# A change to a kernel

A Trainium2 kernel in raw Bass. Each change is traced through the code before it is run; then its result is given, and at the end why.

## The inputs

From the reference program:

~~~python
kernel_name = 'mk_cond_resid_d4_seqx_r2_8e0f27'
~~~

The reference program's inputs, by name, type and shape:

~~~text
x: float32 [4, 1024, 512]
cond_1024: float32 [4, 512]
L0_cond_Wx: float32 [512, 512]
L0_cond_Wh: float32 [512, 512]
L0_cond_b: float32 [512]
L1_cond_conv_b: float32 [512]
L1_cond_Wp: float32 [512, 128]
L1_cond_bp: float32 [128]
L1_cond_Ws: float32 [512, 64]
L1_cond_bs: float32 [64]
L1_cond_A_log: float32 [64]
L1_cond_dt_log: float32 [64]
L1_cond_Wo: float32 [64, 512]
L1_cond_bo: float32 [512]
L2_cond_Wx: float32 [512, 2048]
L2_cond_Wh: float32 [512, 2048]
L2_cond_b: float32 [2048]
L3_cond_base_layer: float32 [512, 512]
L3_cond_w1: float32 [512, 512]
L3_cond_b1: float32 [512]
L3_cond_w2: float32 [512, 8192]
L3_cond_b2: float32 [8192]
L3_cond_ln_g: float32 [512]
L3_cond_ln_b: float32 [512]
~~~

## The kernel

This version passes the check below. Parts that the changes do not touch are left out, as marked.

~~~python
import numpy as np
import concourse.bass as bass
from concourse import mybir
from contextlib import ExitStack
F32 = mybir.dt.float32
F16 = mybir.dt.float16
U32 = mybir.dt.uint32
ALU = mybir.AluOpType
ACT = mybir.ActivationFunctionType
AX = mybir.AxisListType
RMAX = bass.bass_isa.ReduceOp.max
P = 128
NB, T, D = 4, 1024, 512
CT = 32
NCH = T // CT
TOK = NB * CT
KB = D // P
QC = 32
NQ = P // QC
G = 4
GB = G * KB
NS = 64
TAPS = 4
RANK = 8
LN_EPS = 1e-5
H_SCALE = 4096.0
R_SCALE = 8192.0
NH = 2
HB = KB // NH
HG = G * HB
HW = HG * QC
RW = KB * QC
LO = 16
XS = 2 * LO
PIECES = [(a, a + 4) for a in range(0, CT, 4)]
W2C = 2048
W2G = 2 * D * RANK // W2C
W2N = W2G * KB
WQ = W2C // NQ
DP = WQ // RANK
W2BUFS = 3
VROWS = 56
XT_STEP = 4
HALO_STEP = 14
OUT_STEPS = [5, 11, 28, 29]
OUT_FREE_STEP = 8
SSM_MMS = [("u", TAPS - 1, b) for b in range(KB)] + [(c, k, b) for c in "BC" for k in range(TAPS) for b in range(KB)]
SSM_CUTS = [0, 9, 18, 27, 36]
EXP_STEP = 2
SERIES_STEP = 3
CT_STEP = 5
L0_STEPS = [6, 7, 8, 10]
X1_STEP = 6
WO_STEP = 9
X2_STEP = 10
HOLD_STEPS = [30, 31]
HS = CT * NB // 2
HT = HS // 2
LOG1P = (1.9999999998028126, 0.66666679307440023, 0.39998690902876916, 0.28620722106320493, 0.21393250697162652, 0.24413067815745709)
ARRIVE_STEP = 20
L2_STEP = 12
W1_STEP = 9
GELU_STEP = 10
W2_STEPS = [11, 12, 13, 14, 15, 16, 17, 18, 19, 20, 21, 23, 24, 25, 27, 28]
LMAX_STEP = 7
LMAX_W = 1024
LMAX_N = KB * G * D // LMAX_W
LSCALE_STEP = LMAX_STEP + LMAX_N
LSPLIT_STEP = LSCALE_STEP + 3
H0_STEPS = [LSPLIT_STEP + G * (k + 1) for k in range(KB)]
WPK_STEP = 3
CB_STEP = 5
AB_EXP_STEP = 1
SSM_PREP_STEP = AB_EXP_STEP + 1
EXP_TABLE_STEP = GELU_STEP + 2
GATE_SCALE_STEP = CT - 2
BASE_STEP = CT + 4
LAYER_STEPS = [CT + s for s in [5, 10, 11, 11] + list(range(12, 28)) + [28] * 3 + [29] * 3 + [30] * 3 + [31] * 3]
LAYER_W = D // 2
LAYER_ALT = 6
FIRST_HOLD = 6
assert len(LAYER_STEPS) == NB * KB * D // LAYER_W and len(W2_STEPS) == W2N
def chunk_work(i):
    return dict(rnn=0 <= i < NCH, l0=i >= 0 and i + 1 < NCH, l0_after=i >= 0 and i + 2 < NCH, mid=1 <= i <= NCH,
                lstm=2 <= i <= NCH + 1, out=3 <= i <= NCH + 2)
FIRST_FULL, LAST_FULL = 4, NCH - 3
assert (LAST_FULL + 1 - FIRST_FULL) % 2 == 0
HEAD = list(range(0, FIRST_FULL))
TAIL = list(range(LAST_FULL + 1, NCH + 3))
def resid_stack_kernel(nc, x, cond, l0_Wx, l0_Wh, l0_b, conv_b, Wp, bp, Ws, bs, A_log, dt_log, Wo, bo,
                       l2_Wx, l2_Wh, l2_b, base, w1, b1, w2, b2, ln_g, ln_b, out):
    ctx = ExitStack()
    with ctx:
        def sb(name, shape, dt=F32):
            return ctx.enter_context(nc.sbuf_tensor(name, shape, dt))
        def pb(name):
            return ctx.enter_context(nc.psum_tensor(name, [P, 512], F32))
        def sem(name):
            return ctx.enter_context(nc.semaphore(name))
        stage = sb("stage", [P, 3 * 2048])
        def reuse(at):
            return stage[:, at * KB * TOK:(at + 1) * KB * TOK]
# ... lines 103 to 117 left out
        b_BC = sb("ssm_bias", [P, 2])
# ... lines 119 to 123 left out
        spt = sb("softplus_A_dt", [P, 2])
# ... lines 125 to 135 left out
        def hidden(v):
            return v.rearrange("p (b t n) -> p b t n", b=KB, t=CT)
        HALO = TAPS - 1
# ... lines 139 to 152 left out
        tr = [[sb(f"lstm_sums_{h}{e}", [P, HG, XS + NB]) for e in range(2)] for h in range(NH)]
        gate = [sb(f"lstm_gates_2c{h}", [P, G + 1, HB * NB]) for h in range(NH)]
        cell = [t[:, G, :] for t in gate]
        prod = [sb(f"lstm_ig_fc{h}", [P, 2, HB * NB]) for h in range(NH)]
        o_s = [sb(f"lstm_o_scaled{h}", [P, HB * NB]) for h in range(NH)]
        tc = [sb(f"lstm_tanh_c{h}", [P, HB * NB]) for h in range(NH)]
        zabs, zmax, ez, den, rden, sr, qr, bt, ct, drive, pol_a, pol_b, st_ = [
            stage[:, 3 * 512 + HS * q:3 * 512 + HS * (q + 1)] for q in range(13)]
        wpk = stage[:, 6 * 512:10 * 512].rearrange("p (k b c) -> p k b c", k=TAPS, b=KB)
        wo2 = stage[:, 10 * 512:11 * 512]
        y = stage[:, 11 * 512:11 * 512 + TOK].rearrange("p (t n) -> p t n", n=NB)
        states = st_.rearrange("p (t n) -> p t n", n=2)
        st0 = sb("state0", [P, 2])
        spw = sb("softplus_work", [P, 9, 2])
        whl32 = wxl
        xl_flat = [t[:, :, :, :].rearrange("p t g n -> p (t g n)") for t in xl]
        w1s = xl_flat[1].rearrange("p (k n) -> p k n", k=KB)
        w2s = [layer[:, q, :, :].rearrange("p k d -> p (k d)") for q in range(W2BUFS)]
        whr32 = layer[:, W2BUFS - 1, :, :]
        xw = xl_flat[0].rearrange("p (e r a d) -> p e r a d", e=2, r=RANK, d=DP)
        xab = sb("x_a", [RANK, NB, D])
        b2q = xl_flat[1].rearrange("p (g n) -> p g n", g=W2G)
        xbb = xl_flat[1][0:RANK, :].rearrange("p (n d) -> p n d", n=NB)
# ... lines 176 to 181 left out
        psL0, psL1, psR, psOut, psX, psS, psA, psB = [pb(n) for n in
            ("ps_lstm0", "ps_lstm1", "ps_rnn", "ps_out", "ps_x", "ps_ssm", "ps_lstm_in_a", "ps_lstm_in_b")]
        psL = (psL0, psL1)
        arg_r = psR[:, RW:RW + KB * NB].rearrange("p (g n) -> p g n", n=NB)
        arg = [psL0[:, HW + h * HG * NB:HW + (h + 1) * HG * NB].rearrange("p (g n) -> p g n", n=NB) for h in range(NH)]
        psI = (psA, psB)
        def layer_bank(v):
            return psX if v >= LAYER_ALT and v % 2 else psOut
        d_rnnw, d_rnnx, d_x0, d_rows, d_crow, d_lstmw, d_w1, d_wx, d_ssm, d_xab, d_base, d_b2 = [sem(n) for n in
            ("d_rnnw", "d_rnnx", "d_x0", "d_rows", "d_crow", "d_lstmw", "d_w1", "d_wx", "d_ssm", "d_xab", "d_base", "d_b2")]
        d_w2 = [sem(f"d_w2_{q}") for q in range(W2BUFS)]
        q_id, q_vec, q_cleared = [sem(n) for n in ("q_id", "vec_chain", "cleared")]
        (rows_mm, x0_mm, x0_t, xr0_mm, rmax, rmax_all, r_scaled, r_hi, r_split, rnn_h0_mm, ln_var, ln_std, ln_rows, ln_mm, ln_t,
         w1_mm, hm_t, hm_ready, w2_mm, xw_raw, xw_ready, lmax_s, lmax_all, l_scaled, l_src, l_hi, l_split, lstm_h0_mm, ab_exp,
         ssm_consts, layer_mm, layer_ready, wpk_ready, cb_mm, cb_ready, lmax_row, lmax_top) = [sem(n) for n in (
# ... lines 197 to 215 left out
        def rows(w):
            return w.rearrange("(k p) n -> p k n", p=P)
        def pipeline(eng, body):
            for i in range(NCH + 3):
                body(i, i % 2, i, chunk_work(i), chunk_work(i - 1))
        def next_chunk(eng, name):
            eng.wait_ge(go[name], 1)
            eng.sem_clear(go[name])
        @block.sync
        def _(sp):
            x_v = x.rearrange("n (i t) d -> i n t d", t=CT)
            out_v = out.rearrange("n (i t) d -> i n t d", t=CT)
            def load_w2(q):
                g, k = q // KB, q % KB
                sp.dma_start(w2s[q % W2BUFS], w2[P * k:P * (k + 1), W2C * g:W2C * (g + 1)]).then_inc(d_w2[q % W2BUFS], 16)
# ... lines 231 to 236 left out
            for h in range(2):
                sp.dma_start(wo2[NS * h:NS * (h + 1), :], Wo[:, :]).then_inc(d_ssm, 16)
            sp.dma_start(whl32[:, :, :], rows(l2_Wh)).then_inc(d_lstmw, 16)
            sp.dma_start(w1s, rows(w1)).then_inc(d_w1, 16)
            for q in range(W2BUFS - 1):
                load_w2(q)
            def body(i, par, known, w, p):
                S, S_last = sets[par], sets[1 - par]
                if known == 1:
                    sp.wait_ge(l_split, NH * KB * G)
                    sp.wait_ge(lstm_h0_mm, KB)
                    sp.dma_start(wxl[:, :, :], rows(l2_Wx)).then_inc(d_wx, 16)
                if w["l0_after"]:
                    sp.wait_ge(S["xT_mm"], 1)
                    sp.dma_start(xrow[:, :], x_v[i + 2]).then_inc(S["next_x_arrived"], 16)
                if known == 0:
                    sp.wait_ge(r_split, KB)
                    sp.wait_ge(rnn_h0_mm, 1)
                    sp.wait_ge(w1_mm, 1)
                    for q in range(NQ):
                        sp.dma_start(b2q[QC * q:QC * q + NB, :, :],
                                     b2.rearrange("(g q n) -> q g n", q=NQ, n=WQ)[q:q + 1].to_broadcast([NB, W2G, WQ])).then_inc(d_b2, 16)
                    for q in range(W2BUFS - 1, W2N):
                        if q >= W2BUFS:
                            sp.wait_ge(w2_mm, q - W2BUFS + 1)
                        load_w2(q)
                    sp.dma_start(baseI, rows(base)).then_inc(d_base, 16)
                    for e, dst in ((0, xab[:, :, :]), (1, xbb)):
                        sp.wait_ge(xw_ready, W2G // 2 * (e + 1))
                        for q in range(NQ):
                            for n in range(NB):
                                sp.dma_start(dst[:, n, :].rearrange("r (a q d) -> r a q d", q=NQ, d=DP)[:, :, q, :],
                                             xw[QC * q + n:QC * q + n + 1, e, :, :, :]).then_inc(d_xab, 16)
                if p["out"]:
                    sp.wait_ge(S_last["out_stored"], 16 * NB)
                sp.wait_ge(arrive, 4)
                sp.sem_clear(set_range[1 - par])
                sp.sem_clear(arrive)
                for e in go.values():
                    sp.sem_inc(e, 1)
                if w["out"]:
                    sp.wait_ge(S["out_ready"], 1)
                    for n in range(NB):
                        sp.dma_start(out_v[i - 3, n], orow[CT * n:CT * (n + 1), :]).then_inc(S["out_stored"], 16)
# ... lines 281 to 283 left out
        def _(pool):
            nc.gpsimd.memset(ident[:, :], 0.0).then_inc(q_id, 1)
            pool.wait_ge(q_id, 1)
            nc.gpsimd.affine_select(out=ident[:, :], in_=ident[:, :], compare_op=ALU.not_equal, fill=1.0, base=0,
                                    pattern=[[-1, P]], channel_multiplier=1).then_inc(q_id, 1)
            pool.wait_ge(q_id, 2)
            nc.gpsimd.memset(y, 0.0).then_inc(q_id, 1)
            pool.wait_ge(q_id, 3)
            pool.wait_ge(rmax, 1)
            nc.gpsimd.partition_all_reduce(wmaxa[:, 0:1], wmax[:, 0:1], P, RMAX).then_inc(rmax_all, 1)
            def body(_i, par, known, w, p):
                S, S_last = sets[par], sets[1 - par]
                n = [0]
                def step(ins):
                    n[0] += 1
                    ins.then_inc(S["pool_done"], 1)
                    pool.wait_ge(S["pool_done"], n[0])
                Q = nc.gpsimd
                def fill(s):
                    for h in range(NH):
                        if s >= 2:
                            pool.wait_ge(S[f"lstm_summed{h}"], s - 1)
                        elif p["lstm"]:
                            pool.wait_ge(S_last[f"lstm_summed{h}"], CT - 1 + s)
                        Q.tensor_copy(tr[h][s % 2][:, :, XS:XS + NB],
                                      xl[par][:, s, h * HG:(h + 1) * HG, :]).then_inc(S[f"lstm_in_ready{h}"], 1)
                def fill_rnn(s):
                    if s >= 2:
                        pool.wait_ge(S["rnn_summed"], s - 1)
                    else:
                        if p["rnn"]:
                            pool.wait_ge(S_last["rnn_summed"], CT - 1 + s)
                        if s == 0 and p["l0"]:
                            pool.wait_ge(S_last["l0_ready"], KB)
                        if s == 0 and known == 0:
                            pool.wait_ge(x0_t, 1 + KB)
                    Q.tensor_copy(tr_r[s % 2][:, :, XS:XS + NB], xr[par][:, :, s, :]).then_inc(S["rnn_x_filled"], 1)
                def x1_piece(a, z, par=par, S=S):
                    pool.wait_ge(S["rnn_tanh"], z)
                    Q.tensor_tensor(x1T[par][:, :, HALO + a:HALO + z, :], xT[par][:, :, a:z, :], hr[:, :, a:z, :], ALU.add
                                    ).then_inc(S["x1_ready"], 1)
                def x3_piece(a, z, par=par, S=S):
                    for h in range(NH):
                        pool.wait_ge(S[f"lstm_h_ready{h}"], z)
                    Q.tensor_tensor(x3s[par][:, :, a:z, :], x2s[par][:, :, a:z, :], hl[:, :, a:z, :], ALU.add
                                    ).then_inc(S["x3_ready"], 1)
# ... lines 330 to 369 left out
        def _(act):
# ... lines 371 to 379 left out
            act.dma_start(vrow[52:56, :], row(ln_b, P)).then_inc(d_rows, 16)
            act.dma_start(nrow[0:2, :], row(bp, NS)).then_inc(d_rows, 16)
            act.dma_start(nrow[2:3, :], row(bs, NS)).then_inc(d_rows, 16)
            act.dma_start(nrow[3:4, :], row(A_log, NS)).then_inc(d_rows, 16)
            act.dma_start(nrow[4:5, :], row(dt_log, NS)).then_inc(d_rows, 16)
            act.wait_ge(ln_var, 1)
            nc.scalar.activation(stat[:, 3:4], stat[:, 2:3], ACT.Sqrt).then_inc(ln_std, 1)
            act.wait_ge(x0_mm, 1)
            nc.scalar.activation(xT[0].rearrange("p b t n -> p b n t"),
                                 psX[:, :].rearrange("p (b n t) -> p b n t", b=KB, n=NB), ACT.Identity).then_inc(x0_t, 1)
            act.dma_start(xrow[:, :], x.rearrange("n (i t) d -> i n t d", t=CT)[1]).then_inc(x_arrived, 16)
            nc.scalar.activation(stat[:, 6:7], stat[:, 2:3], ACT.Tanh).then_inc(ln_std, 1)
            act.wait_ge(r_scaled, 1)
            for k in range(KB):
                nc.scalar.activation(whr[:, k, 0, :, :].rearrange("p j (b c) -> p j b c", b=KB),
                                     whr32[:, k, :].rearrange("p (b j c) -> p j b c", b=KB, c=QC),
                                     ACT.Identity, scale=wscale[:, 0:1]).then_inc(r_hi, 1)
            act.wait_ge(r_scaled, 2)
            for m in range(KB):
                act.wait_ge(xr0_mm, m // 2 + 1)
                nc.scalar.activation(xr[0][:, m, :, :], (psA, psB)[m // 2][:, TOK * m:TOK * (m + 1)].rearrange("p (t n) -> p t n", n=NB),
                                     ACT.Identity, bias=b_rsc[:, m:m + 1], scale=xscale_r[:, :]).then_inc(x0_t, 1)
            gate_scale = act.alloc_register("gate_scale")
            rnn_scale = act.alloc_register("rnn_scale")
            act.reg_load(rnn_scale, unscale[0:1, 0:1].bitcast(U32))
            A = nc.scalar
            def body(_i, par, known, w, p):
                S, S_last = sets[par], sets[1 - par]
                def hidden_layer():
                    act.wait_ge(hm_t, 1)
                    for m in range(KB):
                        A.activation(hmT[:, m, 0:NB], hm_arg[:, m, 0:NB], ACT.Gelu, bias=b1T[:, m:m + 1]).then_inc(hm_ready, 1)
                def low_rank_rows(g):
                    act.wait_ge(w2_mm, KB * (g + 1))
                    A.activation(xw[:, g // (W2G // 2), :, g % (W2G // 2), :],
                                 (psB, psOut)[g % 2][:, 0:WQ].rearrange("p (d r) -> p r d", r=RANK), ACT.Copy).then_inc(xw_raw, 1)
                def lstm_weights(u):
                    k, g = u // G, u % G
                    src = whl32[:, k, g * D:(g + 1) * D]
                    if u == 0:
                        act.wait_ge(l_scaled, 1)
                    A.activation(src, src, ACT.Identity, scale=lgate[:, g // (G - 1):g // (G - 1) + 1]).then_inc(l_src, 1)
                    act.wait_ge(l_src, u + 1)
                    for h in range(NH):
                        A.activation(whl[:, k, h, 0, :, g * HB * QC:(g + 1) * HB * QC].rearrange("p j (b c) -> p j b c", b=HB),
                                     src.rearrange("p (h b j c) -> p h j b c", h=NH, b=HB, j=NQ)[:, h], ACT.Copy).then_inc(l_hi, 1)
                def gates(h, s):
                    act.wait_ge(S[f"lstm_summed{h}"], s + 1)
                    A.activation(gate[h][:, 0:G, :].rearrange("p g q -> p (g q)"), psL0[:, HW + h * HG * NB:HW + (h + 1) * HG * NB],
                                 ACT.Tanh, scale=gate_scale).then_inc(S[f"lstm_gated{h}"], 1)
                def out_gate(h, s):
                    act.wait_ge(S[f"lstm_gated{h}"], s + 1)
                    A.activation(o_s[h][:, :], gate[h][:, 2, :], ACT.Copy, scale=H_SCALE, bias=H_SCALE)
                def tanh_cell(h, s):
                    act.wait_ge(S[f"lstm_cell{h}"], s + 1)
                    A.activation(tc[h][:, :], cell[h], ACT.Tanh, scale=0.5).then_inc(S[f"lstm_tanhc{h}"], 1)
                for s in range(CT):
                    if w["lstm"]:
                        gates(0, s)
                        out_gate(0, s)
                        gates(1, s)
                        tanh_cell(0, s)
# ... lines 442 to 445 left out
                    if w["rnn"]:
                        act.wait_ge(S["rnn_summed"], s + 1)
                        A.activation(hr[:, :, s, :], arg_r, ACT.Tanh, scale=rnn_scale).then_inc(S["rnn_tanh"], 1)
                    if s == ARRIVE_STEP:
                        act.sem_inc(arrive, 1)
                    if known in (0, 1) and LSPLIT_STEP <= CT * known + s < LSPLIT_STEP + KB * G:
                        lstm_weights(CT * known + s - LSPLIT_STEP)
                    if known == 0:
# ... lines 454 to 457 left out
                        if WPK_STEP <= s < WPK_STEP + TAPS * KB // 2:
                            if s == WPK_STEP:
                                act.wait_ge(d_ssm, 16 * 4)
                            for u in range(2 * (s - WPK_STEP), 2 * (s - WPK_STEP + 1)):
                                k, b = u // KB, u % KB
                                A.activation(wpk[:, k, b, :], wp[:, b, :], ACT.Copy, scale=condT[:, b, k:k + 1]).then_inc(wpk_ready, 1)
                        if s == AB_EXP_STEP:
                            A.activation(spw[:, 0, :], ab, ACT.Abs).then_inc(ab_exp, 1)
                            act.wait_ge(ab_exp, 1)
                            A.activation(spw[:, 1, :], spw[:, 0, :], ACT.Exp, scale=-1.0).then_inc(ab_exp, 1)
                        if s == EXP_TABLE_STEP:
                            A.activation(spw[:, 8, :], spw[:, 0, :], ACT.Exp, scale=-1.0)
                        if s == GATE_SCALE_STEP:
                            act.reg_load(gate_scale, unscale[0:1, 1:2].bitcast(U32))
                    if w["l0"]:
# ... lines 473 to 477 left out
                        if s - 1 in L0_STEPS:
                            m = L0_STEPS.index(s - 1)
                            act.wait_ge(S["l0_mm"], m + 1)
                            A.activation(xr[1 - par][:, m, :, :],
                                         (psA, psX if known == 0 else psB)[m % 2][:, TOK * m:TOK * (m + 1)].rearrange("p (t n) -> p t n", n=NB),
                                         ACT.Identity, bias=b_rsc[:, m:m + 1], scale=xscale_r[:, :]).then_inc(S["l0_ready"], 1)
                    if w["mid"]:
                        if s == EXP_STEP:
                            act.wait_ge(S["b_mm"], 1)
                            A.activation(zabs, psS[:, 0:HS], ACT.Abs, bias=b_BC[:, 0:1]).then_inc(S["act_done"], 1)
                            act.wait_ge(S["act_done"], 1)
                            A.activation(ez, zabs, ACT.Exp, scale=-1.0).then_inc(S["exp_ready"], 1)
                        if s == EXP_STEP + 1:
                            A.activation(zmax, psS[:, 0:HS], ACT.Relu, bias=b_BC[:, 0:1]).then_inc(S["exp_ready"], 1)
                        if s == CT_STEP:
                            act.wait_ge(S["c_mm"], 1)
                            A.activation(ct, psB[:, 0:HS], ACT.Tanh, bias=b_BC[:, 1:2]).then_inc(S["ct_ready"], 1)
                        if X2_STEP <= s < X2_STEP + 2:
                            act.wait_ge(S["wo_mm"], 1)
                            for b in range(2 * (s - X2_STEP), 2 * (s - X2_STEP + 1)):
                                A.activation(x2[:, b, :, :], psX[:, TOK * b:TOK * (b + 1)].rearrange("p (t n) -> p t n", n=NB),
                                             ACT.Identity, bias=b_out[:, b:b + 1]).then_inc(S["x2_ready"], 1)
                        if s == X2_STEP + 2:
                            act.wait_ge(S["x2_ready"], KB)
# ... lines 502 to 504 left out
                        if L2_STEP < s <= L2_STEP + GB:
# ... lines 506 to 509 left out
                            A.activation(xl[1 - par][:, :, h * HG + g * HB + hb, :],
                                         psI[b % 2][:, TOK * b:TOK * (b + 1)].rearrange("p (t n) -> p t n", n=NB), ACT.Identity,
                                         bias=b_lsc[:, h, g, hb:hb + 1],
                                         scale=xscale[:, g // (G - 1):g // (G - 1) + 1]).then_inc(S["l2_ready"], 1)
                    if p["out"] and s == OUT_FREE_STEP:
                        act.wait_ge(S_last["out_stored"], 16 * NB)
                    if w["out"] and s == OUT_STEPS[-1] + 1:
                        act.wait_ge(S["out_mm"], 1)
                        A.activation(orow[:, :], psOut[:, :], ACT.Copy, scale=0.5 / H_SCALE).then_inc(S["out_ready"], 1)
                next_chunk(act, "act")
            pipeline(act, body)
        @block.vector
        def _(vec):
            n = [0]
            def prep(ins, wait=True):
                n[0] += 1
                ins.then_inc(q_vec, 1)
                if wait:
                    vec.wait_ge(q_vec, n[0])
            V = nc.vector
            CLEAR = [hrs[:, :, :], hls[:, :, :], cell[0], cell[1], st0[:, :], x1T[0][:, :, :, :], psL0[:, :], psL1[:, :], psR[:, :],
# ... lines 531 to 540 left out
            prep(V.reduce_sum(stat[:, 4:5], lnq[:, :], axis=AX.X))
            V.tensor_scalar(stat[:, 2:3], stat[:, 4:5], 1.0 / D, LN_EPS, ALU.mult, ALU.add).then_inc(ln_var, 1)
            vec.wait_ge(d_rnnw, 16)
            V.tensor_reduce(wmax[:, 0:1], whr32.rearrange("p k n -> p (k n)"), AX.X, ALU.max, apply_absolute_value=True).then_inc(rmax, 1)
            def scales(e, hs):
                prep(V.tensor_scalar(wpow[:, e:e + 1], wmaxa[:, e:e + 1], 1e-18, None, ALU.max))
                prep(V.tensor_scalar(wpow[:, e:e + 1].bitcast(U32), wpow[:, e:e + 1].bitcast(U32), 0x7F800000, None, ALU.bitwise_and))
                prep(V.tensor_scalar(wscale[:, e:e + 1].bitcast(U32), wpow[:, e:e + 1].bitcast(U32), 0x7F800000, None, ALU.bitwise_xor))
                prep(V.tensor_scalar(wscale[:, e:e + 1], wscale[:, e:e + 1], 4096.0, None, ALU.mult), wait=False)
                prep(V.tensor_scalar(unscale[:, e:e + 1], wpow[:, e:e + 1], 0.5 / 4096.0 / hs, None, ALU.mult))
            vec.wait_ge(rows_mm, 3)
# ... lines 552 to 571 left out
            def prepare(r):
# ... lines 573 to 617 left out
                if SSM_PREP_STEP <= r < SSM_PREP_STEP + 4:
                    a_exp, a_max, a_den, a_s, a_q, a_0, a_1 = [spw[:, q, :] for q in range(1, 8)]
                    if r == SSM_PREP_STEP:
                        vec.wait_ge(ab_exp, 2)
                        prep(V.tensor_scalar(a_max, ab, 0.0, None, ALU.max), wait=False)
                        prep(V.tensor_scalar(a_den, a_exp, 2.0, None, ALU.add))
                        prep(V.reciprocal(a_den, a_den))
# ... lines 625 to 640 left out
                if r == BASE_STEP:
                    vec.wait_ge(d_base, 16)
                    vec.wait_ge(q_id, 2)
                    for b in range(KB):
                        d = baseI[:, b, P * b:P * (b + 1)]
                        prep(V.scalar_tensor_tensor(out=d, in0=ident[:, :], scalar=2.0, in1=d, op0=ALU.mult, op1=ALU.add), wait=(b == KB - 1))
                for v in [v for v, at in enumerate(LAYER_STEPS) if at == r]:
                    u, own = v // 2, slice(LAYER_W * (v % 2), LAYER_W * (v % 2 + 1))
                    vec.wait_ge(layer_mm, v + 1)
                    V.tensor_tensor(layer[:, u // KB, u % KB, own], layer_bank(v)[:, 0:LAYER_W], baseI[:, u % KB, own], ALU.add
                                    ).then_inc(layer_ready, 1)
            def body(_i, par, known, w, p):
                S, S_last = sets[par], sets[1 - par]
                n = [0]
                def mark(ins):
                    n[0] += 1
                    ins.then_inc(S["vec_done"], 1)
                    return n[0]
                def half(t, h):
                    return t[:, h * HB:(h + 1) * HB]
                def transpose(h, s):
                    if known == 2 and s == 0:
                        vec.wait_ge(lstm_h0_mm, KB)
                    vec.wait_ge(S[f"lstm_mm{h}"], s + 1)
                    return mark(V.transpose(tr[h][s % 2][:, :, 0:QC], psL[h][:, 0:HW].rearrange("p (g c) -> p g c", c=QC)))
                def reduce(h, s, at):
                    vec.wait_ge(S["vec_done"], at)
                    three = tr[h][s % 2][:, :, :].rearrange("p g (s n) -> p g s n", n=NB)[:, :, 0:XS // NB + 1:LO // NB, :]
                    V.tensor_reduce(arg[h], three.rearrange("p g s n -> p g n s"), AX.X, ALU.add
                                    ).then_inc(S[f"lstm_summed{h}"], 1)
                def products(h, s):
                    vec.wait_ge(S[f"lstm_gated{h}"], s + 1)
                    return mark(V.scalar_tensor_tensor(out=prod[h][:, :, :], in0=gate[h][:, 0:2, :], scalar=1.0,
                                                       in1=gate[h][:, G - 1:G + 1, :], op0=ALU.add, op1=ALU.mult))
                def new_cell(h, at):
                    vec.wait_ge(S["vec_done"], at)
                    V.scalar_tensor_tensor(out=cell[h], in0=prod[h][:, 1, :], scalar=0.5, in1=prod[h][:, 0, :],
                                           op0=ALU.mult, op1=ALU.add).then_inc(S[f"lstm_cell{h}"], 1)
                def next_x_filled(h, s):
                    if s + 1 < CT:
                        vec.wait_ge(S[f"lstm_in_ready{h}"], s + 2)
                def tanh_done(h, s):
                    vec.wait_ge(S[f"lstm_tanhc{h}"], s + 1)
                o3 = [t[:, :].rearrange("p (b n) -> p b n", b=HB) for t in o_s]
                t3 = [t[:, :].rearrange("p (b n) -> p b n", b=HB) for t in tc]
                def h_part(h, s):
                    return mark(V.tensor_tensor(half(hl, h)[:, :, s, :], o3[h], t3[h], ALU.mult))
                def hi_part(h):
                    return mark(V.tensor_tensor(half(hls, h)[:, :, 0:NB], o3[h], t3[h], ALU.mult))
                def lo_part(h, s, at):
                    vec.wait_ge(S["vec_done"], at)
                    V.tensor_tensor(half(hls, h)[:, :, LO:LO + NB], half(hl, h)[:, :, s, :], half(hls, h)[:, :, 0:NB], ALU.subtract
                                    ).then_inc(S[f"lstm_h_ready{h}"], 1)
                def ssm_stage(s, part):
# ... lines 695 to 697 left out
                    if s == SERIES_STEP and part == 2:
                        vec.wait_ge(S["vec_done"], m_den[0])
                        mark(V.reciprocal(rden[:, 0:HT], den[:, 0:HT]))
                    if s == SERIES_STEP + 1 and part == 0:
                        m_den[0] = mark(V.reciprocal(rden[:, HT:HS], den[:, HT:HS]))
                    if s == SERIES_STEP + 1 and part == 2:
                        vec.wait_ge(S["vec_done"], m_den[0])
                        at = mark(V.tensor_tensor(sr, ez, rden, ALU.mult))
                        vec.wait_ge(S["vec_done"], at)
                        m_q[0] = mark(V.tensor_tensor(qr, sr, sr, ALU.mult))
                    if s == SERIES_STEP + 2 and part == 0:
                        vec.wait_ge(S["vec_done"], m_q[0])
                        m_p[0] = mark(V.tensor_scalar(pol_a, qr, LOG1P[5], None, ALU.mult))
                    if s == SERIES_STEP + 2 and part == 2:
# ... lines 712 to 718 left out
                    if s == SERIES_STEP + 4 and part == 0:
                        vec.wait_ge(S["exp_ready"], 2)
                        vec.wait_ge(S["vec_done"], m_p[0])
                        m_p[0] = mark(V.tensor_tensor(bt, pol_b, zmax, ALU.add))
                    if s == SERIES_STEP + 4 and part == 2:
                        vec.wait_ge(S["vec_done"], m_p[0])
                        at = mark(V.scalar_tensor_tensor(out=drive, in0=psS[:, HS:2 * HS], scalar=b_u, in1=bt, op0=ALU.add, op1=ALU.mult))
                        vec.wait_ge(S["vec_done"], at)
                        scan(0)
                    if s == SERIES_STEP + 5 and part == 0:
                        m_p[0] = scan(1)
                    if s == SERIES_STEP + 5 and part == 2:
                        vec.wait_ge(S["vec_done"], m_p[0])
                        vec.wait_ge(S["ct_ready"], 1)
                        mark(V.tensor_copy(st0[:, :], states[:, CT - 1, :]))
                        if known == 1:
                            vec.wait_ge(q_id, 3)
                        for h in range(2):
                            own = slice(NS * h, NS * (h + 1))
                            V.scalar_tensor_tensor(out=y[own, :, 2 * h:2 * h + 2], in0=states[own], scalar=spt[own, 1:2],
                                                   in1=ct.rearrange("p (t n) -> p t n", n=2)[own], op0=ALU.mult, op1=ALU.mult
                                                   ).then_inc(S["y_ready"], 1)
                def series(out_, in_, c, x_):
                    vec.wait_ge(S["vec_done"], m_p[0])
                    m_p[0] = mark(V.scalar_tensor_tensor(out=out_, in0=in_, scalar=c, in1=x_, op0=ALU.add, op1=ALU.mult))
                def scan(j):
                    dv = drive.rearrange("p (t n) -> p t n", n=2)
                    return mark(V.tensor_tensor_scan(states[:, :, j], decay[:, :], dv[:, :, j], st0[:, j:j + 1], ALU.mult, ALU.add))
                m_den, m_q, m_p = [0], [0], [0]
                def transpose_rnn(s):
                    if known == 0 and s == 0:
                        vec.wait_ge(rnn_h0_mm, 1)
                    vec.wait_ge(S["rnn_x_filled"], s + 1)
                    vec.wait_ge(S["rnn_mm"], s + 1)
                    return mark(V.transpose(tr_r[s % 2][:, :, 0:QC], psR[:, 0:RW].rearrange("p (g c) -> p g c", c=QC)))
                def reduce_rnn(s, at):
                    vec.wait_ge(S["vec_done"], at)
                    three = tr_r[s % 2][:, :, :].rearrange("p g (s n) -> p g s n", n=NB)[:, :, 0:XS // NB + 1:LO // NB, :]
                    V.tensor_reduce(arg_r, three.rearrange("p g s n -> p g n s"), AX.X, ALU.add).then_inc(S["rnn_summed"], 1)
                def rnn_hi(S_, s):
                    vec.wait_ge(S_["rnn_tanh"], s + 1)
                    V.tensor_scalar(hrs[:, :, 0:NB], hr[:, :, s, :], R_SCALE, None, ALU.mult).then_inc(S_["rnn_h_hi"], 1)
                def rnn_lo(S_, s):
                    vec.wait_ge(S_["rnn_h_hi"], s + 1)
                    V.scalar_tensor_tensor(out=hrs[:, :, LO:LO + NB], in0=hr[:, :, s, :], scalar=R_SCALE, in1=hrs[:, :, 0:NB],
                                           op0=ALU.mult, op1=ALU.subtract).then_inc(S_["rnn_h_ready"], 1)
# ... lines 765 to 770 left out
                for s in range(CT):
# ... lines 772 to 804 left out
                        reduce_rnn(s, r_at)
                    if w["mid"]:
                        ssm_stage(s, 2)
                    if w["rnn"] and (s + 1 < CT or not w["lstm"]):
                        rnn_hi(S, s)
                        rnn_lo(S, s)
                    if known in (0, 1):
                        prepare(CT * known + s)
                next_chunk(vec, "vec")
            pipeline(vec, body)
        @block.tensor
        def _(pe):
            mm = nc.tensor.matmul
            def hold(n, bank=psS):
                for _ in range(n):
                    mm(bank[:, 3 * TOK:4 * TOK], ident[:, :], ident[:, :], start=True, stop=True)
            pe.wait_ge(q_id, 2)
            hold(FIRST_HOLD, psOut)
            pe.wait_ge(d_x0, 16)
# ... lines 824 to 826 left out
            pe.wait_ge(d_rows, 16 * 12)
            mm(psS[:, 0:VROWS], vrow[:, :], ident[0:VROWS, 0:VROWS], start=True, stop=True).then_inc(rows_mm, 1)
            for h in range(2):
                mm(psS[NS * h:NS * (h + 1), VROWS:VROWS + 5], nrow[:, :], ident[0:5, 0:5], start=True, stop=True,
                   tile_position=(0, NS * h)).then_inc(rows_mm, 1)
            hold(FIRST_HOLD, psOut)
            pe.wait_ge(x0_t, 1)
# ... lines 834 to 843 left out
            def light(r):
                s = r % CT
                if r < CT:
                    return (r > 0 and s not in (XT_STEP, CB_STEP) and r not in W2_STEPS and r not in H0_STEPS
                            and s not in L0_STEPS)
                return s == X2_STEP + 1
            def prepare(r, S):
# ... lines 851 to 882 left out
                if r == LSCALE_STEP:
                    pe.wait_ge(lmax_s, 1)
                    mm(psL1[0:1, 0:P], wmax[:, 1:2], ident[:, :], start=True, stop=True).then_inc(lmax_row, 1)
                if r == LSCALE_STEP + 1:
                    pe.wait_ge(lmax_top, 1)
                    mm(psL1[:, P:P + 1], ident[0:1, 0:1].to_broadcast([1, P]), wmaxa[0:1, 1:2], start=True, stop=True).then_inc(lmax_all, 1)
                if r in H0_STEPS:
                    k = H0_STEPS.index(r)
# ... lines 891 to 900 left out
                for v in [v for v, at in enumerate(LAYER_STEPS) if at == r]:
                    u, own = v // 2, slice(LAYER_W * (v % 2), LAYER_W * (v % 2 + 1))
                    if v == 0:
                        pe.wait_ge(d_xab, 16 * 2 * NQ * NB)
                        pe.wait_ge(xw_raw, W2G)
                    if v == LAYER_ALT + 1:
                        pe.wait_ge(S["x2_ready"], KB)
                    if v >= 1:
                        pe.wait_ge(layer_ready, v - 1 if v > LAYER_ALT else v)
                    w_ = xab[:, u // KB, P * (u % KB):P * (u % KB + 1)]
                    mm(layer_bank(v)[:, 0:LAYER_W], w_, xbb[:, u // KB, own], start=True, stop=True).then_inc(layer_mm, 1)
            def body(_i, par, known, w, p):
                S, S_last = sets[par], sets[1 - par]
                for s in range(CT):
                    if s == ARRIVE_STEP:
# ... lines 916 to 920 left out
                        def products(h, k, parts=(0, 1)):
                            for e in parts:
                                for j in range(NQ):
                                    ins = mm(psL[h][QC * j:QC * j + LO + NB, 0:HW], hls[:, k, :], whl[:, k, h, e, j, :],
                                             start=(k == 0 and e == 0), stop=(k == KB - 1 and e == 1), tile_position=(0, QC * j))
                            return ins
# ... lines 927 to 958 left out
                            for k in range(KB):
                                for e in range(2):
                                    for j in range(NQ):
                                        last = mm(psR[QC * j:QC * j + LO + NB, 0:RW], hrs[:, k, :], whr[:, k, e, j, :],
                                                  start=(k == 0 and e == 0), stop=(k == KB - 1 and e == 1), tile_position=(0, QC * j))
                            last.then_inc(S["rnn_mm"], 1)
                    if known in (0, 1):
                        prepare(CT * known + s, S)
                    if w["out"] and s in OUT_STEPS:
                        k = OUT_STEPS.index(s)
                        if k == 0:
                            pe.wait_ge(S_last["x3_ready"], len(PIECES))
                            if known == 3:
                                pe.wait_ge(layer_ready, len(LAYER_STEPS))
                            if p["out"]:
                                pe.wait_ge(S_last["out_ready"], 1)
# ... lines 975 to 987 left out
                    if w["mid"] and s < len(SSM_CUTS) - 1:
# ... lines 989 to 994 left out
                        for q in range(SSM_CUTS[s], SSM_CUTS[s + 1]):
# ... lines 996 to 998 left out
                            for h in range(2):
                                o_ = dict(u=psS[NS * h:NS * (h + 1), HS:2 * HS], B=psS[NS * h:NS * (h + 1), 0:HS],
                                          C=psB[NS * h:NS * (h + 1), 0:HS])[c]
# ... lines 1002 to 1006 left out
                                last.then_inc(S["c_mm"], 1)
                    if w["l0"] and s in L0_STEPS:
                        m = L0_STEPS.index(s)
                        if m == 0:
                            pe.wait_ge(S["xT_ready"], 1)
                        if m == 1 and w["mid"]:
                            pe.wait_ge(S["ct_ready"], 1)
                        if m >= 2:
                            pe.wait_ge(S["l0_ready"], m - 1)
                        for k in range(KB):
                            last = rnn_in(mm, wxr, xT[1 - par], (psA, psX if known == 0 else psB)[m % 2], m, k)
                        last.then_inc(S["l0_mm"], 1)
                    if w["mid"] and X1_STEP <= s < X1_STEP + KB:
# ... lines 1020 to 1023 left out
                           start=(b == 0), stop=False)
                    if s in HOLD_STEPS and known != 1:
                        hold(3)
                    elif known in (0, 1) and light(CT * known + s):
                        hold(3)
                    if w["mid"] and s == WO_STEP:
                        pe.wait_ge(S["y_ready"], 2)
                        for b in range(KB):
                            last = mm(psX[:, TOK * b:TOK * (b + 1)], wo2[:, P * b:P * (b + 1)], y.rearrange("p t n -> p (t n)"),
                                      start=False, stop=(b == KB - 1))
                        last.then_inc(S["wo_mm"], 1)
                    if w["mid"] and L2_STEP <= s < L2_STEP + GB:
                        u = s - L2_STEP
                        g, b = u // KB, u % KB
                        if u == 0:
                            if known == 1:
# ... lines 1040 to 1051 left out
            pipeline(pe, body)
def x_transpose(mm, xrow, psX, ident, b):
    w_ = xrow[:, P * b:P * (b + 1)]
    return mm(psX[:, TOK * b:TOK * (b + 1)], w_, ident[:, :], start=True, stop=True)
def rnn_in(mm, wxr, xT, psI, m, k):
    w_ = wxr[:, k, P * m:P * (m + 1)]
    return mm(psI[:, TOK * m:TOK * (m + 1)], w_, xT[:, k, :, :].rearrange("p t n -> p (t n)"),
              start=(k == 0), stop=(k == KB - 1))
N_CLEAR = 13
_INS = ['x', 'cond_1024', 'L0_cond_Wx', 'L0_cond_Wh', 'L0_cond_b', 'L1_cond_conv_b', 'L1_cond_Wp', 'L1_cond_bp',
# ... lines 1062 to 1064 left out
def kernel(**inputs):
# ... lines 1066 to 1069 left out
    for name in _INS:
        a = np.ascontiguousarray(inputs[name])
        arrays[f"in_{name}"] = a
        args.append(nc.dram_tensor(f"in_{name}", a.shape, mybir.dt.from_np(a.dtype), kind="ExternalInput").ap())
    out = nc.dram_tensor("out_0", (NB, T, D), F32, kind="ExternalOutput").ap()
# ... lines 1075 to 1078 left out
~~~

## The check

Each version is built for the chip and then run in the instruction-level simulator with its race detector on. The run must end, and the outputs must be finite and agree with the reference within bounds. A version can fail by a data race, a semaphore race, a deadlock, NaN or inf, wrong values, a read of memory that it has not written, or a refusal by the build. The simulator fills memory that was never written with NaN and refuses most reads of bytes that still belong to an earlier tile. The race detector takes semaphore waits and drains, with what follows from them, as order. Queue order serves between TensorE's matmuls and transposes, except in the row-tile case below; on another engine it does not order a compute instruction's write after an earlier compute instruction's read, whatever the distance. It also counts as data races, when nothing orders them, two engines on one PSUM bank and 32-partition quadrant, reads included; two matmuls from different row tiles of one tiling mode into one bank and quadrant; and two Pool instructions in which different Q7 cores both read or both write the same 16 partitions, the cores being counted from each operand's start partition. A wait on an engine's compute instruction covers its earlier compute instructions. Most reads of SBUF or PSUM bytes last written under another tensor's name are refused, padding included.

## Change 1, to the kernel above

~~~diff
--- before.py
+++ after.py
@@ -42,18 +42,18 @@
 VROWS = 56
 XT_STEP = 4
 HALO_STEP = 14
-OUT_STEPS = [5, 11, 28, 29]
+OUT_STEPS = [11, 28, 29, 30]
 OUT_FREE_STEP = 8
 SSM_MMS = [("u", TAPS - 1, b) for b in range(KB)] + [(c, k, b) for c in "BC" for k in range(TAPS) for b in range(KB)]
-SSM_CUTS = [0, 9, 18, 27, 36]
+SSM_CUTS = [0, 7, 15, 23, 31, 31, 36]
 EXP_STEP = 2
 SERIES_STEP = 3
-CT_STEP = 5
+CT_STEP = 6
 L0_STEPS = [6, 7, 8, 10]
 X1_STEP = 6
 WO_STEP = 9
 X2_STEP = 10
-HOLD_STEPS = [30, 31]
+HOLD_STEPS = [31]
 HS = CT * NB // 2
 HT = HS // 2
 LOG1P = (1.9999999998028126, 0.66666679307440023, 0.39998690902876916, 0.28620722106320493, 0.21393250697162652, 0.24413067815745709)
@@ -75,7 +75,7 @@
 EXP_TABLE_STEP = GELU_STEP + 2
 GATE_SCALE_STEP = CT - 2
 BASE_STEP = CT + 4
-LAYER_STEPS = [CT + s for s in [5, 10, 11, 11] + list(range(12, 28)) + [28] * 3 + [29] * 3 + [30] * 3 + [31] * 3]
+LAYER_STEPS = [CT + s for s in [5, 10, 11, 11] + list(range(12, 28)) + [28, 28, 29, 29, 30, 30, 31, 31, CT + 11, CT + 28, CT + 29, CT + 30]]
 LAYER_W = D // 2
 LAYER_ALT = 6
 FIRST_HOLD = 6
@@ -156,11 +156,11 @@
         prod = [sb(f"lstm_ig_fc{h}", [P, 2, HB * NB]) for h in range(NH)]
         o_s = [sb(f"lstm_o_scaled{h}", [P, HB * NB]) for h in range(NH)]
         tc = [sb(f"lstm_tanh_c{h}", [P, HB * NB]) for h in range(NH)]
-        zabs, zmax, ez, den, rden, sr, qr, bt, ct, drive, pol_a, pol_b, st_ = [
-            stage[:, 3 * 512 + HS * q:3 * 512 + HS * (q + 1)] for q in range(13)]
+        zabs, zmax, ez, den, rden, sr, qr, bt, drive, pol_a, pol_b, st_ = [
+            stage[:, 3 * 512 + HS * q:3 * 512 + HS * (q + 1)] for q in range(12)]
         wpk = stage[:, 6 * 512:10 * 512].rearrange("p (k b c) -> p k b c", k=TAPS, b=KB)
         wo2 = stage[:, 10 * 512:11 * 512]
-        y = stage[:, 11 * 512:11 * 512 + TOK].rearrange("p (t n) -> p t n", n=NB)
+        y, ct = [stage[:, 11 * 512 + TOK * q:11 * 512 + TOK * (q + 1)].rearrange("p (h q) -> p h q", h=2) for q in range(2)]
         states = st_.rearrange("p (t n) -> p t n", n=2)
         st0 = sb("state0", [P, 2])
         spw = sb("softplus_work", [P, 9, 2])
@@ -187,6 +187,7 @@
         psI = (psA, psB)
         def layer_bank(v):
             return psX if v >= LAYER_ALT and v % 2 else psOut
+        cell_p = [psL1[:, HW:HW + HB * NB], psR[:, RW + KB * NB:RW + KB * NB + HB * NB]]
         d_rnnw, d_rnnx, d_x0, d_rows, d_crow, d_lstmw, d_w1, d_wx, d_ssm, d_xab, d_base, d_b2 = [sem(n) for n in
             ("d_rnnw", "d_rnnx", "d_x0", "d_rows", "d_crow", "d_lstmw", "d_w1", "d_wx", "d_ssm", "d_xab", "d_base", "d_b2")]
         d_w2 = [sem(f"d_w2_{q}") for q in range(W2BUFS)]
@@ -240,9 +241,16 @@
             sp.dma_start(w1s, rows(w1)).then_inc(d_w1, 16)
             for q in range(W2BUFS - 1):
                 load_w2(q)
+            def layer_rows(e, dst):
+                sp.wait_ge(xw_ready, W2G // 2 * (e + 1))
+                for q in range(NQ):
+                    for n in range(NB):
+                        sp.dma_start(dst[:, n, :].rearrange("r (a q d) -> r a q d", q=NQ, d=DP)[:, :, q, :],
+                                     xw[QC * q + n:QC * q + n + 1, e, :, :, :]).then_inc(d_xab, 16)
             def body(i, par, known, w, p):
                 S, S_last = sets[par], sets[1 - par]
                 if known == 1:
+                    layer_rows(1, xbb)
                     sp.wait_ge(l_split, NH * KB * G)
                     sp.wait_ge(lstm_h0_mm, KB)
                     sp.dma_start(wxl[:, :, :], rows(l2_Wx)).then_inc(d_wx, 16)
@@ -261,12 +269,7 @@
                             sp.wait_ge(w2_mm, q - W2BUFS + 1)
                         load_w2(q)
                     sp.dma_start(baseI, rows(base)).then_inc(d_base, 16)
-                    for e, dst in ((0, xab[:, :, :]), (1, xbb)):
-                        sp.wait_ge(xw_ready, W2G // 2 * (e + 1))
-                        for q in range(NQ):
-                            for n in range(NB):
-                                sp.dma_start(dst[:, n, :].rearrange("r (a q d) -> r a q d", q=NQ, d=DP)[:, :, q, :],
-                                             xw[QC * q + n:QC * q + n + 1, e, :, :, :]).then_inc(d_xab, 16)
+                    layer_rows(0, xab[:, :, :])
                 if p["out"]:
                     sp.wait_ge(S_last["out_stored"], 16 * NB)
                 sp.wait_ge(arrive, 4)
@@ -287,7 +290,7 @@
             nc.gpsimd.affine_select(out=ident[:, :], in_=ident[:, :], compare_op=ALU.not_equal, fill=1.0, base=0,
                                     pattern=[[-1, P]], channel_multiplier=1).then_inc(q_id, 1)
             pool.wait_ge(q_id, 2)
-            nc.gpsimd.memset(y, 0.0).then_inc(q_id, 1)
+            nc.gpsimd.memset(ct, 0.0).then_inc(q_id, 1)
             pool.wait_ge(q_id, 3)
             pool.wait_ge(rmax, 1)
             nc.gpsimd.partition_all_reduce(wmaxa[:, 0:1], wmax[:, 0:1], P, RMAX).then_inc(rmax_all, 1)
@@ -432,7 +435,7 @@
                     A.activation(o_s[h][:, :], gate[h][:, 2, :], ACT.Copy, scale=H_SCALE, bias=H_SCALE)
                 def tanh_cell(h, s):
                     act.wait_ge(S[f"lstm_cell{h}"], s + 1)
-                    A.activation(tc[h][:, :], cell[h], ACT.Tanh, scale=0.5).then_inc(S[f"lstm_tanhc{h}"], 1)
+                    A.activation(tc[h][:, :], cell_p[h], ACT.Tanh, scale=0.5).then_inc(S[f"lstm_tanhc{h}"], 1)
                 for s in range(CT):
                     if w["lstm"]:
                         gates(0, s)
@@ -490,8 +493,12 @@
                         if s == EXP_STEP + 1:
                             A.activation(zmax, psS[:, 0:HS], ACT.Relu, bias=b_BC[:, 0:1]).then_inc(S["exp_ready"], 1)
                         if s == CT_STEP:
+                            if known == 1:
+                                act.wait_ge(q_id, 3)
                             act.wait_ge(S["c_mm"], 1)
-                            A.activation(ct, psB[:, 0:HS], ACT.Tanh, bias=b_BC[:, 1:2]).then_inc(S["ct_ready"], 1)
+                            for h in range(2):
+                                own = slice(NS * h, NS * (h + 1))
+                                A.activation(ct[own, h, :], psB[own, 0:HS], ACT.Tanh, bias=b_BC[own, 1:2]).then_inc(S["ct_ready"], 1)
                         if X2_STEP <= s < X2_STEP + 2:
                             act.wait_ge(S["wo_mm"], 1)
                             for b in range(2 * (s - X2_STEP), 2 * (s - X2_STEP + 1)):
@@ -674,8 +681,11 @@
                                                        in1=gate[h][:, G - 1:G + 1, :], op0=ALU.add, op1=ALU.mult))
                 def new_cell(h, at):
                     vec.wait_ge(S["vec_done"], at)
-                    V.scalar_tensor_tensor(out=cell[h], in0=prod[h][:, 1, :], scalar=0.5, in1=prod[h][:, 0, :],
+                    V.scalar_tensor_tensor(out=cell_p[h], in0=prod[h][:, 1, :], scalar=0.5, in1=prod[h][:, 0, :],
                                            op0=ALU.mult, op1=ALU.add).then_inc(S[f"lstm_cell{h}"], 1)
+                def keep_cell(h):
+                    return mark(V.scalar_tensor_tensor(out=cell[h], in0=prod[h][:, 1, :], scalar=0.5, in1=prod[h][:, 0, :],
+                                                       op0=ALU.mult, op1=ALU.add))
                 def next_x_filled(h, s):
                     if s + 1 < CT:
                         vec.wait_ge(S[f"lstm_in_ready{h}"], s + 2)
@@ -729,15 +739,10 @@
                         m_p[0] = scan(1)
                     if s == SERIES_STEP + 5 and part == 2:
                         vec.wait_ge(S["vec_done"], m_p[0])
-                        vec.wait_ge(S["ct_ready"], 1)
+                        vec.wait_ge(S["ct_ready"], 2)
                         mark(V.tensor_copy(st0[:, :], states[:, CT - 1, :]))
-                        if known == 1:
-                            vec.wait_ge(q_id, 3)
-                        for h in range(2):
-                            own = slice(NS * h, NS * (h + 1))
-                            V.scalar_tensor_tensor(out=y[own, :, 2 * h:2 * h + 2], in0=states[own], scalar=spt[own, 1:2],
-                                                   in1=ct.rearrange("p (t n) -> p t n", n=2)[own], op0=ALU.mult, op1=ALU.mult
-                                                   ).then_inc(S["y_ready"], 1)
+                        V.scalar_tensor_tensor(out=y, in0=st_.rearrange("p (h q) -> p h q", h=1).to_broadcast([P, 2, HS]),
+                                               scalar=spt[:, 1:2], in1=ct, op0=ALU.mult, op1=ALU.mult).then_inc(S["y_ready"], 1)
                 def series(out_, in_, c, x_):
                     vec.wait_ge(S["vec_done"], m_p[0])
                     m_p[0] = mark(V.scalar_tensor_tensor(out=out_, in0=in_, scalar=c, in1=x_, op0=ALU.add, op1=ALU.mult))
@@ -808,8 +813,13 @@
                     if w["rnn"] and (s + 1 < CT or not w["lstm"]):
                         rnn_hi(S, s)
                         rnn_lo(S, s)
-                    if known in (0, 1):
+                    if w["lstm"]:
+                        keep_cell(0)
+                        kept_at = keep_cell(1)
+                    if known in (0, 1, 2):
                         prepare(CT * known + s)
+                if w["lstm"]:
+                    vec.wait_ge(S["vec_done"], kept_at)
                 next_chunk(vec, "vec")
             pipeline(vec, body)
         @block.tensor
@@ -962,7 +972,7 @@
                                         last = mm(psR[QC * j:QC * j + LO + NB, 0:RW], hrs[:, k, :], whr[:, k, e, j, :],
                                                   start=(k == 0 and e == 0), stop=(k == KB - 1 and e == 1), tile_position=(0, QC * j))
                             last.then_inc(S["rnn_mm"], 1)
-                    if known in (0, 1):
+                    if known in (0, 1, 2):
                         prepare(CT * known + s, S)
                     if w["out"] and s in OUT_STEPS:
                         k = OUT_STEPS.index(s)
@@ -1010,7 +1020,7 @@
                         if m == 0:
                             pe.wait_ge(S["xT_ready"], 1)
                         if m == 1 and w["mid"]:
-                            pe.wait_ge(S["ct_ready"], 1)
+                            pe.wait_ge(S["ct_ready"], 2)
                         if m >= 2:
                             pe.wait_ge(S["l0_ready"], m - 1)
                         for k in range(KB):
@@ -1027,10 +1037,10 @@
                     elif known in (0, 1) and light(CT * known + s):
                         hold(3)
                     if w["mid"] and s == WO_STEP:
-                        pe.wait_ge(S["y_ready"], 2)
+                        pe.wait_ge(S["y_ready"], 1)
                         for b in range(KB):
-                            last = mm(psX[:, TOK * b:TOK * (b + 1)], wo2[:, P * b:P * (b + 1)], y.rearrange("p t n -> p (t n)"),
-                                      start=False, stop=(b == KB - 1))
+                            last = mm(psX[:, TOK * b:TOK * (b + 1)].rearrange("p (t h n) -> p h t n", h=2, n=2), wo2[:, P * b:P * (b + 1)],
+                                      y.rearrange("p h (t n) -> p h t n", n=2), start=False, stop=(b == KB - 1))
                         last.then_inc(S["wo_mm"], 1)
                     if w["mid"] and L2_STEP <= s < L2_STEP + GB:
                         u = s - L2_STEP
~~~

### Trace

1. The diff, in order.
   - `OUT_STEPS` moves to 11, 28, 29, 30. `SSM_CUTS` has seven entries, `CT_STEP` is 6 and `HOLD_STEPS` is [31].
   - `LAYER_STEPS` sends its last four entries to CT + (CT+11, CT+28, CT+29, CT+30).
   - `ct` becomes a [P, 2, 64] block beside `y` in `stage`, and `y` is reshaped.
   - `cell_p` is new: psL1 columns 256..263 and psR columns 144..151.
   - On SP, `layer_rows(1, xbb)` moves to chunk 1, and `layer_rows(0, xab)` stays in chunk 0.
   - On Pool, the memset clears `ct` instead of `y`.
   - On ACT, `tanh_cell` reads `cell_p`, and `ct` is written in two halves, so `ct_ready` reaches 2.
   - On Vector, `new_cell` writes PSUM, `keep_cell` writes SBUF, `y` is one instruction, `prepare` runs in chunk 2 too, and there is a wait on `kept_at`.
   - On TensorE, `prepare` runs in chunk 2, the waits are `ct_ready` 2 and `y_ready` 1, and the `Wo` product uses permuted views.

2. Constants. NB=4, KB=4, CT=32, TOK=128, HS=64, HB=2, HG=8, HW=256, RW=128. `LAYER_STEPS` has 4+16+8+4 = 32 entries, and the assert wants 4·4·512/256 = 32. `SSM_CUTS` ends at 36, the length of `SSM_MMS` (4+32). The last output step 30 puts ACT's evacuation at 31, still inside the chunk.

3. SSM timing. B products end at index 20, and the cut by step 2 is 23, so `EXP_STEP` = 2 still follows `b_mm` in program position. C ends in step 5, and ACT takes it at step 6. TensorE overwrites psB at L0 step 7 after `ct_ready` 2, which both half activations supply. The empty cut at step 4 meets partly hidden code (lines 989 to 1006), which cannot be judged.

4. `y` and `ct`. Their columns are 5632..5759 and 5760..5887 of 6144, so they fit. ACT writes `ct[own, h, :]`. The other halves come from the Pool memset, and ACT's `act.wait_ge(q_id, 3)` precedes the `ct_ready` that Vector waits for, so the zeros are ordered. The product covers [P, 2, 64], so all of `y` is written. In `Wo`, column t·4+h·2+n of psX pairs with `y[h, t, n]`, the old token order. The counts 2 and 1 match the increments.

5. Does `cell_p[0]` share psL1 with running matmuls? `tanh_cell(0, s)` follows `gates(1, s)` on ACT, which needs `lstm_summed1`, hence the end of that step's psL1 product and its transpose. The next psL1 products need the hidden state from half 0, which depends on `tanh_done`. Where Vector places `new_cell(0)` against `transpose(1)` is in lines 772 to 804, left out. The printed part shows no conflict.

6. Does `cell_p[1]` collide in psR? ACT's RNN tanh stands after the cell work in its step, and the next RNN matmul needs `rnn_lo`, which follows that tanh. The place of `transpose_rnn` and the exact place of `reduce_rnn` among the LSTM instructions are hidden, so a Vector access to psR beside ACT's `tanh_cell(1)` cannot be excluded or shown. The operands are fp32 in PSUM, which both engines may access.

7. `keep_cell`. It reads `prod`, already waited for by `new_cell`. The next step's `reduce` waits on a later `vec_done` mark, which covers both `keep_cell` instructions before `products` reads `cell` or rewrites `prod`. The last step has `vec.wait_ge(S["vec_done"], kept_at)`. This closes.

8. SP. `layer_rows(1, xbb)` in chunk 1 reads `xw`, in `xl_flat[0]`. TensorE's v=0 at chunk 1 step 5 waits `d_xab` for 16·2·NQ·NB, both halves. ACT's first L2 write into `xl[0]` at chunk 1 step 13 depends on a later TensorE product. The DMA source therefore lives long enough.

9. Late layer products. r = 75, 92, 93, 94 are chunk 2 steps 11, 28, 29, 30, carrying v = 28, 29, 30, 31. The banks are psOut, psX, psOut, psX. psX was evacuated by the x2 activations at steps 10 and 11. No output product runs in chunk 2, and chunk 3 waits `layer_ready` 32. What do these products read? `mm(layer_bank(v)[:, 0:LAYER_W], w_, xbb[:, u // KB, own], ...)` reads `xbb`, and `xbb = xl_flat[1][0:RANK, :]` is the `xl[1]` buffer itself, partitions 0..7.

10. Who writes `xl[1]` in chunk 2? There `mid` holds and par = 0, so ACT executes `A.activation(xl[1 - par][:, :, h * HG + g * HB + hb, :], ...)` into `xl[1]`. The guard is `L2_STEP < s <= L2_STEP + GB`, steps 13 to 28. Each write covers all 32 time positions of one of 16 column groups on all partitions. Together they cover all 2048 floats, the whole of `xbb`. Before the change every layer product fell in chunk 1, whose par = 1 writes `xl[0]`, so `xbb` survived.

11. By product. v=28 at step 11 precedes TensorE's first L2 product at step 12, so its read comes before ACT's write at step 13. v=29 has u = 14 and reads `xbb[:, 3, 256:512]`, floats 1792..2047, i.e. time positions 28..31 of every group. v=30 and v=31 read rows of n = 3 at steps 29 and 30. By then most of these bytes hold scaled LSTM inputs.

12. Is v=29 ordered against the last L2 write? ACT makes that write at its step 28, after `gates(0, 28)`, which needs the step 28 LSTM products. TensorE's printed wait for v=29 is `pe.wait_ge(layer_ready, v - 1 ...)`, that is 28, met by Vector's chunk 2 step 11 add. TensorE's recurrent work at step 28 needs only hidden state of step 27, produced before ACT's step 28. ACT waits for the L2 product of TensorE step 27, not for v=29. No printed line orders this read and this write in either direction, and both touch partitions 0..7 of the same bytes. The Trainium skill's overview calls unsynchronised concurrent access to the same memory a real hazard, since the engines are independent. Even an accidental order leaves v=29 to 31 with mostly foreign data, so layer rows for n = 3 would be wrong.

13. Weighing. The unordered ACT write of `xl[1]` against TensorE's read of `xbb` is the firm finding, and the detector is expected to report it during chunk 2, before outputs are compared. Wrong values would follow from the same overlap. The hidden psR ordering is a lesser possible conflict of the same class. The forecast is a data race.

Verdict before the run: it fails with a data race (chance of passing: 4 in 100).

### Result

The version failed with a data race.

~~~text
RaceCondition: Single-core race (core 0)
READ(lstm_in_1) without proper synchronization with prior op WRITE(lstm_in_1) which is Activation instruction #426, but this READ is only synchronized with Activation instructions through #425.
Prior Instruction I-9557 : ACT Activation wait:S[l2_mm_0]>=15 out=[dt.float32@lstm_in_1_set+56:[[2048, 128], [64, 32], [1, 4]]] in=[dt.float32@ps_lstm_in_a_set+256:[[512, 128], [1, 128]], dt.float32@b_lstm_scaled_set+14:[[16, 128], [1, 1]], dt.float32@lstm_in_scale_set+1:[[2, 128], [1, 1]], 0] func=ActivationFunctionType.Identity  update:S[l2_ready_0]++1
Current Instruction I-72368 :  PE Matmult wait:S[layer_ready]>=28 out=[dt.float32@ps_x_set:[[512, 128], [1, 256]]] in=[dt.float32@lstm_in_1_set+1792:[[2048, 8], [1, 256]], dt.float32@x_a_set+1792:[[2048, 8], [1, 128]]] start_tensor_calc=True stop_tensor_calc=True tile_size=(32, 128) tile_position=(0, 0)  update:S[layer_mm]++1
~~~

## Trying a fix

Steps 9 to 12 of the trace found it: the TensorE read of `lstm_in_1` at +1792, waiting `layer_ready` >= 28, is v=29 reading `xbb`; the Activation write at +56 is the last L2 write into `xl[1]`. The late products must precede TensorE's step 12, using only `psOut`, since `psX` is busy.

~~~diff
--- before.py
+++ after.py
@@ -76,7 +76,8 @@
 GATE_SCALE_STEP = CT - 2
 BASE_STEP = CT + 4
-LAYER_STEPS = [CT + s for s in [5, 10, 11, 11] + list(range(12, 28)) + [28, 28, 29, 29, 30, 30, 31, 31, CT + 11, CT + 28, CT + 29, CT + 30]]
+LAYER_STEPS = [CT + s for s in [5, 10, 11, 11] + list(range(12, 28)) + [28, 28, 29, 29, 30, 30, 31, 31, CT + 8, CT + 9, CT + 10, CT + 11]]
 LAYER_W = D // 2
 LAYER_ALT = 6
+LAYER_LATE = 28
 FIRST_HOLD = 6
 assert len(LAYER_STEPS) == NB * KB * D // LAYER_W and len(W2_STEPS) == W2N
@@ -187,5 +188,5 @@
         psI = (psA, psB)
         def layer_bank(v):
-            return psX if v >= LAYER_ALT and v % 2 else psOut
+            return psX if LAYER_ALT <= v < LAYER_LATE and v % 2 else psOut
         cell_p = [psL1[:, HW:HW + HB * NB], psR[:, RW + KB * NB:RW + KB * NB + HB * NB]]
         d_rnnw, d_rnnx, d_x0, d_rows, d_crow, d_lstmw, d_w1, d_wx, d_ssm, d_xab, d_base, d_b2 = [sem(n) for n in
@@ -917,5 +918,5 @@
                         pe.wait_ge(S["x2_ready"], KB)
                     if v >= 1:
-                        pe.wait_ge(layer_ready, v - 1 if v > LAYER_ALT else v)
+                        pe.wait_ge(layer_ready, v - 1 if LAYER_ALT < v <= LAYER_LATE else v)
                     w_ = xab[:, u // KB, P * (u % KB):P * (u % KB + 1)]
                     mm(layer_bank(v)[:, 0:LAYER_W], w_, xbb[:, u // KB, own], start=True, stop=True).then_inc(layer_mm, 1)
~~~

All `xbb` reads now precede the L2 product whose semaphore releases ACT's first `xl[1]` write. Products 28 to 31 share `psOut`, which no output product uses in chunk 2; each of 29 to 31 waits for the preceding add, made one Vector step earlier, so no cycle is expected. The risks are the hidden placement of `baseI`, the hidden LSTM order around `cell_p`, and faults later than step 28 that the first run never reached. Chance of passing: 66 in 100.

The patched version passed the check.

The patched version passed, so the run bears out the cause; it was not run on a chip. It cures the fault and keeps four products in chunk 2, but gives up their later spread and their two banks: v = 29 to 31 each wait for the preceding add. "the last L2 write" is false: +56 is u = 14, the last but one. "using only `psOut`" is too strict: `psX` is free again once `x2_ready` reaches `KB`.

## Why change 1 failed

The rule comes from the message: a read must be synchronized with the earlier write of the same bytes. Before the change all 32 products ran in chunk 1, where par = 1 sends the L2 writes to `xl[0]`, so `xbb` was never refilled under a read.

A chip would be harmed: by the message's own order, earlier column groups are already overwritten when v = 29 reads, so the layer rows are wrong even without the race (values not run).

The trace in hindsight. Steps 9 to 11 decided it, with the alias `xbb` = `xl[1]` and the par = 0 writes; step 12's finding that nothing orders the late writes against v = 29 holds too.

Step 3's "B products end at index 20" holds only as an exclusive bound: u takes 0..3 and B 4..19, so the last B product is index 19.

Step 12 is false: "28, met by Vector's chunk 2 step 11 add". That add is v = 28 and raises the count to 29; 28 is reached by v = 27, at chunk 1 step 31.

Step 12 examined the write at ACT step 28 (u = 15); the message names the one before, u = 14 at step 27.

Steps 3, 5 and 6 left doubts on left-out lines. The failing run names none of them; the patched version leaves `cell_p` and `SSM_CUTS` as they are and passes, so the checker accepts them.

To carry over. When a one-time product is moved into a later chunk, check each operand that is a view of a double-buffered tensor: the parity of the new chunk tells whether that buffer is refilled there, and the place within the chunk whether the read is ordered before the refill, as it is in the patched version.
